# A change to a kernel

A Trainium2 kernel in raw Bass. Each change is traced through the code before it is run; then its result is given, and at the end why.

## The inputs

The reference program's inputs, by name, type and shape:

~~~text
x: float32 [4, 512, 512]
ctx_512: float32 [4, 512, 128]
L0_xattn_W_k: float32 [128, 128]
L0_xattn_b_k: float32 [128]
L0_xattn_ln_gamma: float32 [512]
L0_xattn_ln_beta: float32 [512]
L0_ffn_Wg: float32 [8, 512]
L0_ffn_W1: float32 [8, 352, 512]
L0_ffn_W2: float32 [8, 352, 512]
L0_ffn_W3: float32 [8, 512, 352]
~~~

## The kernel

This version passes the check below. Parts that the changes do not touch are left out, as marked.

~~~python
from contextlib import ExitStack
import numpy as np
import concourse.bass as bass
from concourse import mybir
ALU = mybir.AluOpType
ACT = mybir.ActivationFunctionType
F32, F16, BF16, I32, U32 = mybir.dt.float32, mybir.dt.float16, mybir.dt.bfloat16, mybir.dt.int32, mybir.dt.uint32
AX = mybir.AxisListType
P = 128
B, N, D = 4, 512, 512
C = 128
E, H = 8, 352
T = B * N
TPB = N // P
G = T // P
DC = D // P
HCH = [(0, 128), (128, 128), (256, 96)]
HC = len(HCH)
TOPK = 2
NT = (TOPK * T + E * (P - 1)) // P
# ... lines 21 to 23 left out
NTHR = T // P
W12N, W3N = DC * 2 * H, HC * D
WH = W12N // 2
EARLY = 2
# ... lines 28 to 38 stand in the diff
WSCALE = 2.0 ** 15
def wait(eng, sem, value):
    if isinstance(value, int) and value <= 0:
        return
    eng.wait_ge(sem, value)
def build(nc, x, xT, ctxT, wkT, bk, gamma, beta, wgT, w12, w3, out):
    ctx = ExitStack()
    with ctx:
        def sb(name, shape, dt=F32):
            return ctx.enter_context(nc.sbuf_tensor(name, shape, dt))
        def sem(name):
            return ctx.enter_context(nc.semaphore(name))
# ... lines 51 to 54 left out
        wst = [Wp[:, (e + 1) * 2 * W12N:(e + 2) * 2 * W12N].bitcast(F32) for e in range(E)]
        stage = sb("stage", [P, DC * N + T])
        w3p = [stage[:, o:o + W3N].bitcast(F16) for o in (0, DC * N)]
        xT_s = stage[:, 0:DC * N]
        ctx_s = stage[:, DC * N:DC * N + T]
        wjunk = Wp[:, 0:WH].bitcast(BF16)
        x_s = [W3[:, g * D:(g + 1) * D] if g < G - TPB else stage[:, DC * N + (g - G + TPB) * D:DC * N + (g - G + TPB + 1) * D]
               for g in range(G)]
        wk_s = sb("wk_s", [P, C])
        bk_s = sb("bk_s", [P, 1])
        wg_s = sb("wg_s", [P, DC, E])
        gam_s = sb("gam_s", [P, N])
        beta_s = sb("beta_s", [P, N])
        ng_s = sb("ng_s", [P, 3, ROW])
        kv_s = sb("kv_s", [P, N])
        kvg_s = sb("kvg_s", [P, N])
        kvj_s = sb("kvj_s", [P, TPB, C])
        G_s = sb("G_s", [P, C])
        oT_s = sb("oT_s", [P, N])
        prod_s = sb("prod_s", [P, N])
        L_s = sb("L_s", [P, 2, N])
# ... lines 76 to 82 left out
        ones16 = sb("ones16", [P, P], F16)
        iota = sb("iota", [P, P])
        thr = sb("thr", [P, NTHR])
        tok1 = sb("tok1", [P, G])
# ... lines 87 to 91 left out
        spare_v = sb("spare_v", [1, 16])
# ... lines 93 to 119 left out
        einv = sb("einv", [P, 2])
        xsum = sb("xsum", [P, 2])
        xneg = sb("xneg", [P, 2])
        ssq = sb("ssq", [P, 2])
# ... lines 124 to 130 stand in the diff
        edl = sb("edl", [P, G])
        wden = sb("wden", [P, G])
        wrow = sb("wrow", [P, G, 4])
        oh = sb("oh", [P, G, TOPK, E], F16)
# ... lines 135 to 139 left out
        pick = sb("pick", [P, TPB * TOPK, E])
# ... lines 141 to 146 left out
        csum = sb("csum", [P, B, E], F16)
# ... lines 148 to 150 left out
        posi = sb("posi", [P, G * TOPK], I32)
        qi = sb("qi", [P, G * TOPK], I32)
        ri = sb("ri", [P, G * TOPK], I32)
        qf = sb("qf", [P, G * TOPK], F16)
        rf = sb("rf", [P, G * TOPK], F16)
        steps8 = sb("steps8", [P, P, TPB * TOPK], F16)
        tok16 = sb("tok16", [P, G, TOPK], F16)
# ... lines 158 to 162 left out
        COLS = TPB * TOPK
        oh_r = xT_s[:, 0:P * COLS].bitcast(F16).rearrange("p (a r c) -> p a r c", r=P, c=COLS)
        oh_c = xT_s[:, P * COLS:2 * P * COLS].bitcast(F16).rearrange("p (a r c) -> p a r c", r=P, c=COLS)
        cmp_t = beta_s[:, 0:NQ * E].rearrange("p (t e) -> p t e", e=E)
# ... lines 167 to 172 left out
        hT = [n_s[:, k, 0:HC * P].bitcast(F16).rearrange("p (k c m) -> p k (c m)", k=2, m=P) for k in range(2)]
        ym = [oT_s[:, :], kvj_s[:, :, :].rearrange("p a n -> p (a n)")]
        wm = sb("wm", [P, 2])
        wsel = sb("wsel", [P, 2])
# ... lines 177 to 183 stand in the diff
        s_xT = sem("s_xT")
        s_xl = [sem(f"s_xl{g}") for g in range(G)]
        s_w = [sem(f"s_wl{i}") for i in range(E)]
        s_w3 = [sem(f"s_w3_{i}") for i in range(E)]
        s_wq, s_wqp, s_wsum, s_wmax, s_wrs, s_wsc, s_wrec, s_winv = [
            sem(n) for n in ("s_wq", "s_wqp", "s_wsum", "s_wmax", "s_wrs", "s_wsc", "s_wrec", "s_winv")]
        s_hi, s_lo, s_raw = sem("s_hi"), sem("s_lo"), sem("s_raw")
        s_w3q, s_w3qp, s_w3s, s_w3r, s_w3sc, s_w3rec, s_yinv, s_yt = [
            sem(n) for n in ("s_w3q", "s_w3qp", "s_w3s", "s_w3r", "s_w3sc", "s_w3rec", "s_yinv", "s_yt")]
        s_w3h, s_w3l = sem("s_w3h"), sem("s_w3l")
        s_stn = [sem(f"s_stn{i}") for i in range(4)]
        s_wst = sem("s_wst")
        s_zr = sem("s_zr")
        s_ngam = sem("s_ngam")
        s_kvp, s_kv, s_kneg, s_kvc, s_kvjp, s_kvj = [sem(n) for n in ("s_kvp", "s_kv", "s_kneg", "s_kvc", "s_kvjp", "s_kvj")]
        s_Gp, s_G, s_op, s_o, s_ogp, s_prod, s_mp, s_msq, s_kvg = [
            sem(n) for n in ("s_Gp", "s_G", "s_op", "s_o", "s_ogp", "s_prod", "s_mp", "s_msq", "s_kvg")]
# ... lines 201 to 213 stand in the diff
        s_sct = sem("s_sct")
        NCONST = 21
        def hold(eng, site, *waits):
            for s, v in waits:
                wait(eng, s, v)
            if all(isinstance(v, int) for _, v in waits):
                return
            if eng is nc.vector or eng.engine == nc.vector.engine:
                eng.memset(spare_v[:, site:site + 1], 0.0)
            else:
                eng.tensor_tensor(spare_p[0:1, site:site + 1], half[0:1, :], half[0:1, :], ALU.add)
        def real(b):
            return 0 <= b < B
# ... lines 227 to 231 left out
        def score_bank(g):
            return bank[2 + g % 3] if g > G - TPB else bank[7]
        def ring_free(eng, q):
            eng.wait_ge(s_eoff, 3)
            eng.wait_ge(s_op, B)
# ... lines 237 to 241 left out
        def _(eng):
# ... lines 243 to 245 left out
            def load_x(g):
                eng.dma_start(x_s[g], xrows[g]).then_inc(s_xl[g], 16)
            def load_xT(b):
                eng.wait_ge(s_op, b)
# ... lines 250 to 268 stand in the diff
            def slot(s):
                g = s + XAHEAD
                if TPB < g < G:
# ... lines 272 to 277 stand in the diff
                if row(s - 1):
                    g = s - 1
                    eng.wait_ge(s_x1, g + 1)
                    eng.dma_start(orows[bass.ds(g, 1)].rearrange("a p d -> (a p) d"), x_s[g]).then_inc(s_xl[g], 16)
                    eng.wait_ge(s_n, g + 1)
                    eng.dma_start(nrows[bass.ds(g, 1), :, 0:D].rearrange("a p d -> (a p) d"), n_t[g % 4]).then_inc(s_stn[g % 4], 16)
            def router_store(part):
                g0, g1 = PART[part], PART[part + 1]
                eng.wait_ge(s_w2, part + 1)
                eng.wait_ge(s_wi, g1 // TPB)
                eng.dma_start(nrows[bass.ds(g0, g1 - g0), :, D:ROW].rearrange("g p k -> p g k"),
                              wrow[:, bass.ds(g0, g1 - g0), :]).then_inc(s_wst, 16)
# ... lines 290 to 297 left out
        def _(eng):
            eng.memset(ones16[:, :], 1.0).then_inc(s_const, 1)
# ... lines 300 to 312 left out
            for dst, step, n, first, mul in ((iota, 1, P, 0, 0), (thr, P, NTHR, 0, 0), (tok1, P, G, 1, 1), (dump1, 0, 1, T + 1, 1),
                                             (ecode, NTHR, E, 0, 0), (epart, 0, E, 0, 1)):
                eng.iota(dst[:, :], [[step, n]], base=first, channel_multiplier=mul,
# ... lines 316 to 324 left out
            def scale(g):
# ... lines 326 to 329 left out
            def norm(g):
                k = g % 2
                eng.wait_ge(s_sq, g + 1)
                eng.tensor_tensor(vd[:, k:k + 1], ssq[:, k:k + 1], inv_d[:, :], ALU.mult).then_inc(s_vd, 1)
                eng.wait_ge(s_vd, g + 1)
                eng.tensor_tensor(vr[:, k:k + 1], vd[:, k:k + 1], eps_x[:, :], ALU.add).then_inc(s_vr, 1)
                eng.wait_ge(s_vr, g + 1)
                wait(eng, s_n, g - 1)
                eng.tensor_tensor(rstd[:, k:k + 1], vr[:, k:k + 1], half[:, :], ALU.pow).then_inc(s_rs, 1)
                hold(eng, 0, (s_rs, g + 1), (s_stn[g % 4], 16 * (g // 4)), (s_nTp, g - 3))
# ... lines 340 to 346 stand in the diff
                cols = bass.ds(b * TPB, TPB)
                eng.wait_ge(s_ti, TPB * (b + 1) + 1)
                pair = slice(b % 2 * TPB, (b % 2 + 1) * TPB)
                eng.tensor_tensor(dlt[:, cols], top[:, pair, 1], top[:, pair, 0], ALU.subtract).then_inc(s_dl, 1)
            def router_weights(part):
                g0, g1 = PART[part], PART[part + 1]
                cols = slice(g0, g1)
                eng.wait_ge(s_ed, part + 1)
                eng.tensor_tensor(wden[:, cols], edl[:, cols], ones[:, 0:g1 - g0], ALU.add).then_inc(s_wd, 1)
                eng.wait_ge(s_wd, part + 1)
                w1 = wrow[:, cols, 0:1].rearrange("p g a -> p (g a)")
                w2 = wrow[:, cols, 1:2].rearrange("p g a -> p (g a)")
                eng.tensor_tensor(w1, wden[:, cols], mone[:, 0:1].to_broadcast([P, g1 - g0]), ALU.pow).then_inc(s_w1, 1)
                eng.wait_ge(s_w1, part + 1)
                eng.tensor_tensor(w2, edl[:, cols], w1, ALU.mult).then_inc(s_w2, 1)
            def first_low():
                eng.wait_ge(s_hi, 1)
                eng.tensor_scalar(wst[0][:, 0:WH], wst[0][:, 0:WH], wscale[:, 0:1], None, ALU.mult).then_inc(s_raw, 1)
                eng.wait_ge(s_raw, 1)
                eng.tensor_tensor(Wp[:, W12N:W12N + WH], wst[0][:, 0:WH], Wp[:, 0:WH], ALU.subtract).then_inc(s_lo, 1)
            def weight_root():
                eng.wait_ge(s_wmax, 1)
                eng.tensor_tensor(wrs[:, :], wsum[:, :], half[:, 0:1].to_broadcast([P, E]), ALU.pow).then_inc(s_wrs, 1)
            def slot(s):
                b = batch_at(s, 3, -2)
                if b is not None:
                    router_gap(b)
                if row(s + 1):
                    scale(s + 1)
                b = batch_at(s, 0, 1)
                if b is not None:
# ... lines 378 to 380 left out
                if s == 13:
                    eng.wait_ge(s_mp, B)
# ... lines 383 to 393 left out
            eng.wait_ge(s_idx, 1)
# ... lines 395 to 409 left out
            eng.tensor_tensor(w3rs[:, :], w3sum[:, :], half[:, 0:1].to_broadcast([P, E]), ALU.pow).then_inc(s_w3r, 1)
            for g in range(G):
                eng.wait_ge(s_xl[g], 32)
            eng.wait_ge(s_idx, 2)
# ... lines 414 to 420 left out
        def _(eng):
            eng.wait_ge(s_const, 5)
            eng.activation(spare_a[:, 0:1], half[:, :], ACT.Exp)
            def kv_evac(b):
# ... lines 425 to 427 left out
                eng.activation(kv_s[:, :], bank[0][:, :], ACT.Identity, bias=bk_s[:, 0:1], accum_out=ksum[:, 0:1]).then_inc(s_kv, 1)
            def kvj_evac(b):
# ... lines 430 to 432 left out
                eng.activation(kvj_s[:, :, :].rearrange("p a n -> p (a n)"), bank[1][:, :], ACT.Copy).then_inc(s_kvj, 1)
            def o_evac(b):
# ... lines 435 to 437 left out
                eng.activation(oT_s[:, :], bank[1][:, :], ACT.Copy).then_inc(s_o, 1)
            def scaled(g):
# ... lines 440 to 443 left out
                eng.activation(L_s[:, k, :], bank[2 + g % 3][:, :], ACT.Copy, scale=alpha[:, k:k + 1]).then_inc(s_T, 1)
            def turned(g):
                eng.wait_ge(s_nTp, g + 1)
                eng.wait_ge(s_scp, g + 1)
                eng.activation(nT_s[:, g % 2, :], bank[6][:, :], ACT.Copy).then_inc(s_nT, 1)
            def weigh(g):
# ... lines 450 to 452 left out
                eng.activation(L_s[:, k, :], L_s[:, k, :], ACT.Exp, scale=-1.0, bias=lmin[:, k:k + 1],
                               accum_out=esum[:, k:k + 1]).then_inc(s_E, 1)
            def spread(g):
                k = g % 2
                eng.wait_ge(s_xn, g + 1)
                wait(eng, s_vd, g - 1)
                wait(eng, s_sq, g)
                eng.activation(junk[:, :], x_s[g], ACT.Square, bias=xneg[:, k:k + 1],
                               accum_out=ssq[:, k:k + 1]).then_inc(s_sq, 1)
            def slot(s):
# ... lines 463 to 470 left out
                if b is not None:
                    kv_evac(b)
                b = batch_at(s, 3, 2)
                if b is not None:
                    kvj_evac(b)
                if row(s - 1):
                    spread(s - 1)
                if row(s + 1):
                    weigh(s + 1)
# ... lines 480 to 489 stand in the diff
                wait(eng, s_w3q, k)
                if k == 0:
                    eng.wait_ge(s_wq, 2 * E)
# ... lines 493 to 498 stand in the diff
                eng.activation(edl[:, g0:g1], dlt[:, g0:g1], ACT.Exp).then_inc(s_ed, 1)
            def squares(k, h):
                eng.wait_ge(s_w[k], 16)
                wait(eng, s_wq, 2 * k + h)
                eng.activation(wjunk, wst[k][:, h * WH:(h + 1) * WH], ACT.Square,
                               accum_out=wsq[:, k, h:h + 1]).then_inc(s_wq, 1)
            def w12_high(k, h):
                if k >= E:
                    return
                eng.wait_ge(s_wsc, 1)
                if k == 0:
                    eng.wait_ge(s_w3q, 2)
                wait(eng, s_lo, 2 * k - 1)
# ... lines 512 to 537 stand in the diff
            eng.activation(spare_a[:, 1:2], half[:, :], ACT.Silu)
            for k in range(4, E):
                w3_square(k)
            def mT_evac(t):
                if t < NT:
                    eng.wait_ge(s_mTp, t + 1)
                    wait(eng, s_bp, t - 1)
                    eng.activation(nTm[t % 2][:, 0:D], bank[5][:, :], ACT.Copy, scale=NSCALE).then_inc(s_mT, 1)
            def w3_high(t, e, c):
                if t < NT:
                    wait(eng, s_yp, t - 1)
                    eng.activation(w3p[t % 2][:, c * D:(c + 1) * D], W3[:, bass.ds(e * W3N + c * D, D)], ACT.Copy,
                                   scale=w3sc[:, bass.ds(e, 1)]).then_inc(s_w3h, 1)
            def tile(t):
                r, e = t % 2, None
                if t < NT:
# ... lines 554 to 556 left out
                    eng.activation(act_a[r], bank[r][:, 0:H], ACT.Silu, scale=winv[:, bass.ds(e, 1)]).then_inc(s_a, 1)
                if t > 0:
                    eng.wait_ge(s_hTp, t)
                    wait(eng, s_yp, t - 2)
                    eng.activation(hT[1 - r][:, 0, :], bank[6][:, 0:HC * P], ACT.Copy).then_inc(s_hT, 1)
# ... lines 562 to 564 left out
                w12_high(t + EARLY, 0)
# ... lines 566 to 569 left out
                w12_high(t + EARLY, 1)
                if t > 0:
# ... lines 572 to 574 left out
                    eng.activation(ym[1 - r], ybank(t - 1)[:, :], ACT.Copy, scale=wm[:, 1 - r:2 - r]).then_inc(s_y, 1)
            eng.wait_ge(s_et, 1)
            eng.wait_ge(s_tab, B)
# ... lines 578 to 581 left out
            w12_high(1, 0)
            w12_high(1, 1)
# ... lines 584 to 587 left out
        def _(eng):
            def centre_keys(b):
                eng.wait_ge(s_kv, b + 1)
                eng.tensor_scalar(kneg[:, :], ksum[:, :], -1.0 / N, None, ALU.mult).then_inc(s_kneg, 1)
                eng.wait_ge(s_kneg, b + 1)
                eng.tensor_scalar(kv_s[:, :], kv_s[:, :], kneg[:, 0:1], None, ALU.add).then_inc(s_kvc, 1)
            def gram_copy(b):
                eng.wait_ge(s_Gp, b + 1)
                wait(eng, s_ogp, b)
                eng.tensor_scalar(G_s[:, :], bank[0][:, 0:C], 1.0 / N, None, ALU.mult).then_inc(s_G, 1)
            def square_in(b):
# ... lines 599 to 601 left out
                eng.tensor_tensor(prod_s[:, :], bank[0][:, :], oT_s[:, :], ALU.mult).then_inc(s_prod, 1)
            def mean_square(b):
                eng.wait_ge(s_mp, b + 1)
                eng.tensor_scalar(msq[:, :], bank[1][:, 0:TPB], N * SEPS * XEPS, None, ALU.add).then_inc(s_msq, 1)
            def x_stats(g):
# ... lines 607 to 609 left out
                hold(eng, 3, (s_bn, g + 1))
                eng.bn_aggr(mv[:, k, :], bn[:, k, :]).then_inc(s_mv, 1)
            def scale_in(g):
# ... lines 613 to 616 left out
                eng.tensor_scalar(va[:, k:k + 1], mv[:, k, 1:2], N * SEPS, msq[:, i:i + 1], ALU.mult, ALU.add).then_inc(s_va, 1)
            def classes(q):
                g0, m = q * TPB, TPB
                i0 = g0 % TPB
                eng.wait_ge(s_ti, g0 + m + 1)
                eng.tensor_copy(wrow[:, g0:g0 + m, 2:4], topi[:, i0:i0 + m, 0:2]).then_inc(s_wi, 1)
                eng.wait_ge(s_wi, q + 1)
                eng.tensor_tensor(oh[:, g0:g0 + m, :, :], wrow[:, g0:g0 + m, 2:4, None].to_broadcast([P, m, TOPK, E]),
                                  iota[:, None, None, 0:E].to_broadcast([P, m, TOPK, E]), ALU.is_equal).then_inc(s_oh, 1)
            def class_sums(q):
                g0 = q * TPB
                eng.wait_ge(s_oh, q + 1)
                with nc.allow_low_precision(reason="whole numbers up to 8"):
                    eng.tensor_reduce(csum[:, q, :], oh[:, g0:g0 + TPB, :, :].rearrange("p g k e -> p e (g k)"), AX.X, ALU.add).then_inc(s_cs, 1)
            def places(q):
                g0, m = q * TPB, TPB
                cols = slice(g0 * TOPK, (g0 + m) * TOPK)
                eng.wait_ge(s_rank, q + 1)
                wait(eng, s_pos, q)
                eng.tensor_tensor(pick[:, 0:m * TOPK, :].rearrange("p (g k) e -> p g k e", k=TOPK), oh[:, g0:g0 + m, :, :],
                                  bank[0][:, 0:m * E].rearrange("p (g e) -> p g e", e=E)[:, :, None, :].to_broadcast([P, m, TOPK, E]),
                                  ALU.mult).then_inc(s_pick, 1)
                eng.wait_ge(s_pick, q + 1)
                with nc.allow_low_precision(reason="whole numbers up to 16384"):
                    eng.tensor_reduce(posi[:, cols], pick[:, 0:m * TOPK, :], AX.X, ALU.add).then_inc(s_pos, 1)
                eng.wait_ge(s_pos, q + 1)
                eng.tensor_scalar(ri[:, cols], posi[:, cols], P - 1, None, ALU.bitwise_and).then_inc(s_rq, 1)
                eng.tensor_scalar(qi[:, cols], posi[:, cols], 7, None, ALU.arith_shift_right).then_inc(s_rq, 1)
                eng.wait_ge(s_rq, 2 * q + 1)
                eng.tensor_copy(rf[:, cols], ri[:, cols]).then_inc(s_rqf, 1)
                eng.wait_ge(s_rq, 2 * q + 2)
                eng.tensor_copy(qf[:, cols], qi[:, cols]).then_inc(s_rqf, 1)
            def columns(q):
                g0, m = q * TPB, TPB
                i0, a = g0 % TPB * TOPK, g0 // TPB % 2
                ring_free(eng, q)
                cols, ring = slice(g0 * TOPK, (g0 + m) * TOPK), slice(i0, i0 + m * TOPK)
                shape = [P, P, m * TOPK]
                eng.wait_ge(s_rqf, 2 * q + 1)
# ... lines 656 to 664 stand in the diff
                eng.wait_ge(s_wsum, 1)
                eng.tensor_tensor(wsum[:, :], wsum[:, :], guard[:, :], ALU.max).then_inc(s_wmax, 1)
            def weight_scale():
                eng.wait_ge(s_wrs, 1)
                eng.tensor_scalar(wscale[:, :], wrs[:, :], WSCALE, None, ALU.mult).then_inc(s_wsc, 1)
                eng.tensor_scalar(winvh[:, :], wrs[:, :], 2.0 ** 7 / (WSCALE * NSCALE), None, ALU.mult).then_inc(s_winv, 1)
                eng.reciprocal(wrec[:, :], wrs[:, :]).then_inc(s_wrec, 1)
                eng.wait_ge(s_wrec, 1)
                eng.tensor_scalar(winv[:, :], wrec[:, :], 1.0 / (WSCALE * NSCALE), None, ALU.mult).then_inc(s_winv, 1)
            def w12_low(k, h):
# ... lines 675 to 678 left out
                cols = slice(h * WH, (h + 1) * WH)
                high = Wp[:, 2 * k * W12N:(2 * k + 1) * W12N]
                low = Wp[:, (2 * k + 1) * W12N:(2 * k + 2) * W12N]
                eng.scalar_tensor_tensor(low[:, cols], wst[k][:, cols], wscale[:, k:k + 1], high[:, cols],
                                         ALU.mult, ALU.subtract).then_inc(s_lo, 1)
            def least(g):
                k = g % 2
                hold(eng, 4, (s_T, g + 1), (s_E, g - 1))
                eng.tensor_tensor_reduce(L_s[:, k, :], L_s[:, k, :], beta_s[:, :], 1.0, 3.0e38, ALU.add, ALU.min,
                                         lmin[:, k:k + 1]).then_inc(s_L, 1)
            def residual(g):
# ... lines 690 to 693 left out
                wait(eng, s_sq, g - 1)
                wait(eng, s_n, g - 1)
                eng.scalar_tensor_tensor(x_s[g], L_s[:, k, :], einv[:, k:k + 1], x_s[g], ALU.mult, ALU.add,
                                         accum_out=xsum[:, k:k + 1]).then_inc(s_x1, 1)
                eng.wait_ge(s_x1, g + 1)
                eng.tensor_scalar(xneg[:, k:k + 1], xsum[:, k:k + 1], -1.0 / D, None, ALU.mult).then_inc(s_xn, 1)
# ... lines 700 to 712 stand in the diff
                b = batch_at(s, 3, 1)
                if b is not None:
                    square_in(b)
                if row(s - 2):
# ... lines 717 to 754 stand in the diff
            eng.tensor_copy(tok16[:, :, :], tok1[:, :, None].to_broadcast([P, G, TOPK])).then_inc(s_eoff, 1)
            eng.tensor_copy(eoff[:, :, :], ecode[:, None, :].to_broadcast([P, TPB, E])).then_inc(s_eoff, 1)
            eng.tensor_tensor(espread[:, :], epart[:, :], ecode[:, :], ALU.subtract).then_inc(s_esp, 1)
# ... lines 758 to 773 stand in the diff
            steps = [0]
            def then(ins):
                steps[0] += 1
                ins.then_inc(s_r, 1)
                eng.wait_ge(s_r, steps[0])
            places(B - 1)
            columns(B - 1)
            eng.wait_ge(s_cntp, 1)
            then(eng.tensor_tensor(cmp_n[:, :, :], bank[1][:, 0:E, None].to_broadcast([P, E, NTHR]),
                                   thr[:, None, :].to_broadcast([P, E, NTHR]), ALU.is_gt))
# ... lines 784 to 788 left out
            then(eng.tensor_tensor_reduce(espread[:, :], start[:, :], emask[:, :], 1.0, 0.0, ALU.mult, ALU.add, qstart[:, :]))
            eng.tensor_scalar(sel[:, :], iota[:, 0:NQ], jcol[:, 0:1], qstart[:, 0:1], ALU.subtract, ALU.is_equal).then_inc(s_sel, 1)
            eng.wait_ge(s_tab, B)
            eng.tensor_copy(tabT[:, :], bank[5][:, 0:P]).then_inc(s_tabT, 1)
            eng.wait_ge(s_gp, 1)
            eng.tensor_scalar(gidx[:, :], bank[6][:, 0:NQ], -1.0, 0.0, ALU.add, ALU.max).then_inc(s_idx, 1)
            then(eng.tensor_scalar(tfree[:, 0:NQ], bank[6][:, 0:NQ], 0.0, dump1[:, 0:1], ALU.is_equal, ALU.mult))
            eng.scalar_tensor_tensor(sidx[:, :], bank[6][:, 0:NQ], -1.0, tfree[:, 0:NQ], ALU.add, ALU.add).then_inc(s_idx, 1)
            then(eng.tensor_tensor(cmp_t, iota[:, 0:NQ, None].to_broadcast([P, NQ, E]),
                                   tend[:, None, :].to_broadcast([P, NQ, E]), ALU.is_ge))
# ... lines 799 to 804 left out
            def w3_scale():
                eng.wait_ge(s_w3r, 1)
                eng.tensor_scalar(w3sc[:, :], w3rs[:, :], WSCALE, None, ALU.mult).then_inc(s_w3sc, 1)
                eng.reciprocal(w3rec[:, :], w3rs[:, :]).then_inc(s_w3rec, 1)
                eng.wait_ge(s_winv, 2)
                eng.scalar_tensor_tensor(yinv[:, :], winv[:, :], 2.0 ** 28, winv[:, :], ALU.mult, ALU.mult).then_inc(s_yt, 1)
                eng.wait_ge(s_yt, 1)
                eng.wait_ge(s_w3rec, 1)
                eng.tensor_tensor(yinv[:, :], yinv[:, :], w3rec[:, :], ALU.mult).then_inc(s_yinv, 1)
            def w3_low(t, e, c):
                r = t % 2
                eng.wait_ge(s_w3h, HC * t + c + 1)
                eng.scalar_tensor_tensor(w3p[r][:, W3N + c * D:W3N + (c + 1) * D], W3[:, bass.ds(e * W3N + c * D, D)],
                                         w3sc[:, bass.ds(e, 1)], w3p[r][:, c * D:(c + 1) * D], ALU.mult, ALU.subtract).then_inc(s_w3l, 1)
            def low_rows(t):
                if t < NT:
                    eng.wait_ge(s_mT, t + 1)
                    eng.scalar_tensor_tensor(nTm[t % 2][:, D:2 * D], bank[5][:, :], NSCALE, nTm[t % 2][:, 0:D], ALU.mult,
                                             ALU.subtract).then_inc(s_ml, 1)
            def tile(t):
                r = t % 2
                if t < NT:
# ... lines 827 to 829 left out
                    eng.tensor_scalar(wsel[:, :], ng[t % 3][:, D + 2:D + 4], ecol[:, t:t + 1], yinv[:, bass.ds(e, 1)],
                                      ALU.is_equal, ALU.mult).then_inc(s_ws, 1)
                    eng.wait_ge(s_ws, t + 1)
                    wait(eng, s_y, t - 1)
                    eng.tensor_tensor_reduce(wmul[:, :], wsel[:, :], ng[t % 3][:, D:D + 2], 1.0, 0.0, ALU.mult, ALU.add,
# ... lines 835 to 838 left out
                if t < NT:
# ... lines 840 to 845 left out
                    eng.scalar_tensor_tensor(hid[r], bank[2 + r][:, 0:H], winvh[:, bass.ds(e, 1)], act_a[r], ALU.mult, ALU.mult).then_inc(s_h, 1)
# ... lines 847 to 859 left out
            w12_low(1, 1)
            eng.wait_ge(s_yinv, 1)
            for t in range(NT + 1):
                tile(t)
# ... lines 864 to 869 stand in the diff
                               skip_group_check=True)
            def rank(q):
                g0, m = q * TPB, TPB
                eng.wait_ge(s_eoff, 3)
                eng.wait_ge(s_oh, q + 1)
                wait(eng, s_cs, q)
                eng.wait_ge(s_prod, B)
                wait(eng, s_pick, q)
                eng.matmul(bank[0][:, 0:m * E], ones16[:, :], eoff[:, 0:m, :].rearrange("p a e -> p (a e)"), start=True, stop=False)
                for a in range(m):
                    for earlier in range(q):
                        eng.matmul(bank[0][:, a * E:(a + 1) * E], ones16[:, :], csum[:, earlier, :], start=False, stop=False,
                                   skip_group_check=True)
                    for k in range(TOPK):
                        if a > 0:
                            eng.matmul(bank[0][:, a * E:m * E], ones16[:, :], oh[:, g0:g0 + m - a, k, :], start=False, stop=False,
                                       skip_group_check=True)
                for k in range(TOPK):
                    mm = eng.matmul(bank[0][:, 0:m * E], below[:, :], oh[:, g0:g0 + m, k, :], start=False, stop=(k == TOPK - 1))
                mm.then_inc(s_rank, 1)
            def counts():
                eng.wait_ge(s_wsum, 1)
                eng.wait_ge(s_cs, B)
                for q in range(B):
                    mm = eng.matmul(bank[1][:, 0:E], ones16[:, :], csum[:, q, :], start=(q == 0), stop=(q == B - 1))
                mm.then_inc(s_cntp, 1)
            def table(q):
# ... lines 897 to 903 stand in the diff
                tabled.append(q)
                mm.then_inc(s_tab, 1)
            def keys(b):
                wait(eng, s_prod, b)
                eng.matmul(bank[0][:, :], wk_s[:, :], ctx_s[:, bass.ds(b * N, N)], start=True, stop=True).then_inc(s_kvp, 1)
# ... lines 909 to 920 left out
            def outs(b):
                eng.wait_ge(s_xT, 16 * (b + 1))
                eng.wait_ge(s_kvj, b + 1)
                for c in range(DC):
                    mm = eng.matmul(bank[1][:, :], kvj_s[:, c, :], xT_s[:, c * N:(c + 1) * N], start=(c == 0), stop=(c == DC - 1))
# ... lines 926 to 941 left out
            def turn_n(g):
                eng.wait_ge(s_n, g + 1)
                wait(eng, s_nT, g)
                for c in range(DC):
                    mm = eng.transpose(bank[6][:, c * P:(c + 1) * P], n_t[g % 4][:, c * P:(c + 1) * P], ident[:, :])
                mm.then_inc(s_nTp, 1)
            def weight_norms():
                eng.wait_ge(s_msq, B)
                eng.wait_ge(s_wq, 2 * E)
                eng.matmul(bank[1][:, 0:2 * E], ones[:, :], wsq[:, :, :].rearrange("p e h -> p (e h)"), start=True, stop=True).then_inc(s_wqp, 1)
# ... lines 952 to 958 stand in the diff
                    mm = eng.matmul(score_bank(g)[:, 0:E], nT_s[:, g % 2, c * P:(c + 1) * P], wg_s[:, c, :], start=(c == 0), stop=(c == DC - 1))
                mm.then_inc(s_scp, 1)
            def slot(s):
                b = batch_at(s, 1, 1)
# ... lines 963 to 965 left out
                if b is not None:
                    turn_keys(b)
                b = batch_at(s, 2, 2)
                if b is not None:
# ... lines 970 to 972 left out
                    if b == 2:
                        eng.wait_ge(s_cin, 16 * 2)
                    keys(b)
                if row(s - 5):
# ... lines 977 to 985 stand in the diff
                b = batch_at(s, 1, 1)
                if b is not None:
                    gram_outs(b)
                if row(s + 3):
                    sims(s + 3)
                b = batch_at(s, 0, 1)
                if b is not None:
                    outs(b)
                if row(s - 3):
                    turn_n(s - 3)
                if s == 13:
                    weight_norms()
# ... lines 998 to 1004 stand in the diff
            warm(ones16[:, :], WARM_SLOT)
            gram(0)
            outs(0)
# ... lines 1008 to 1030 stand in the diff
            eng.matmul(bank[6][:, 0:NQ], tabT[:, :], sel[:, :], start=True, stop=True).then_inc(s_gp, 1)
            warm(oh[:, :, :, :].rearrange("p g k e -> p (g k e)"), WARM_GATHER, 7)
            def turn_rows(t):
                if t < NT:
# ... lines 1035 to 1047 left out
            def tile(t):
# ... lines 1049 to 1067 left out
                if t > 0:
# ... lines 1069 to 1072 left out
                    for c, (h0, n) in enumerate(HCH):
                        h_high, h_low = [hT[1 - r][0:n, k, c * P:(c + 1) * P] for k in range(2)]
                        w_high, w_low = [w3p[1 - r][0:n, k * W3N + c * D:k * W3N + (c + 1) * D] for k in range(2)]
                        for k, (h_, w_) in enumerate(((h_high, w_high), (h_low, w_high), (h_high, w_low))):
                            mm = eng.matmul(ybank(t - 1)[:, :], h_, w_, start=(c == 0 and k == 0),
# ... lines 1078 to 1084 stand in the diff
            turn_rows(0)
            for t in range(NT + 1):
                tile(t)
def kernel(x, ctx_512, L0_xattn_W_k, L0_xattn_b_k, L0_xattn_ln_gamma, L0_xattn_ln_beta, L0_ffn_Wg, L0_ffn_W1, L0_ffn_W2, L0_ffn_W3):
    import concourse.bacc as bacc
    from concourse.bass_utils import run_bass_kernel_spmd
    def chunks(a):
        return np.ascontiguousarray(a.reshape(-1, P, a.shape[-1]).transpose(1, 0, 2))
    x = np.asarray(x)
    w1, w2, w3 = np.asarray(L0_ffn_W1), np.asarray(L0_ffn_W2), np.asarray(L0_ffn_W3)
    w12 = np.stack([w1.transpose(0, 2, 1), w2.transpose(0, 2, 1)], axis=2)
    w3t = w3.transpose(0, 2, 1)
    arrays = {
        "x": np.ascontiguousarray(x.reshape(T, D)),
        "xT": np.stack([chunks(x[b].T).reshape(P, DC * N) for b in range(B)]),
        "ctxT": np.ascontiguousarray(np.asarray(ctx_512).reshape(T, C).T),
        "wkT": np.ascontiguousarray(np.asarray(L0_xattn_W_k).T),
        "bk": np.asarray(L0_xattn_b_k).reshape(P, 1),
        "gamma": np.asarray(L0_xattn_ln_gamma).reshape(1, N),
        "beta": np.asarray(L0_xattn_ln_beta).reshape(1, N),
        "wgT": chunks(np.asarray(L0_ffn_Wg).T),
        "w12": np.stack([chunks(w12[e].reshape(D, 2 * H)).reshape(P, DC * 2 * H) for e in range(E)]),
# ... lines 1107 to 1109 left out
    aps = [nc.dram_tensor(f"in_{k}", v.shape, F32, kind="ExternalInput").ap() for k, v in arrays.items()]
# ... lines 1111 to 1113 left out
    return r.results[0]["out_0"][:T].reshape(B, N, D)
~~~

## The check

Each version is built for the chip and then run in the instruction-level simulator with its race detector on. The run must end, and the outputs must be finite and agree with the reference within bounds. A version can fail by a data race, a semaphore race, a deadlock, NaN or inf, wrong values, a read of memory that it has not written, or a refusal by the build. The simulator fills memory that was never written with NaN and refuses most reads of bytes that still belong to an earlier tile. The race detector takes semaphore waits and drains, with what follows from them, as order. Queue order serves between TensorE's matmuls and transposes, except in the row-tile case below; on another engine it does not order a compute instruction's write after an earlier compute instruction's read, whatever the distance. It also counts as data races, when nothing orders them, two engines on one PSUM bank and 32-partition quadrant, reads included; two matmuls from different row tiles of one tiling mode into one bank and quadrant; and two Pool instructions in which different Q7 cores both read or both write the same 16 partitions, the cores being counted from each operand's start partition. A wait on an engine's compute instruction covers its earlier compute instructions. Most reads of SBUF or PSUM bytes last written under another tensor's name are refused, padding included.

## Change 1, to the kernel above

~~~diff
--- before.py
+++ after.py
@@ -28,11 +28,11 @@
 XAHEAD = 8
 FIRST = -3
 W3_ORDER = (4, 5, 6, 7, 0, 1, 2, 3)
-W3_LOAD_SLOT = (9, 10, 11, 12, 13, 14, 15, 16)
+W3_LOAD_SLOT = (11, 12, 13, 14, 14, 15, 15, 16)
 WARM_GATHER = 20
-WARM_DRAIN = 16
+WARM_DRAIN = 6
 WARM_SLOT = 8
-WARM_LATE = 20
+WARM_LATE = 12
 WARM_START = 30
 PART = (0, G - TPB, G)
 NSCALE = 2.0 ** 10
@@ -124,7 +124,6 @@
         vd = sb("vd", [P, 2])
         vr = sb("vr", [P, 2])
         rstd = sb("rstd", [P, 2])
-        sc = sb("sc", [P, E])
         top = sb("top", [P, 2 * TPB, 8])
         topi = sb("topi", [P, TPB, 8], U32)
         dlt = sb("dlt", [P, G])
@@ -177,7 +176,9 @@
         wmul = sb("wmul", [P, 2])
         s_const = sem("s_const")
         s_key = sem("s_key")
+        s_bk = sem("s_bk")
         s_gam = sem("s_gam")
+        s_beta = sem("s_beta")
         s_cin = sem("s_cin")
         s_ctx1 = sem("s_ctx1")
         s_zst = sem("s_zst")
@@ -201,13 +202,13 @@
         s_dl, s_ed, s_wd, s_w1, s_w2, s_wi = [sem(n) for n in ("s_dl", "s_ed", "s_wd", "s_w1", "s_w2", "s_wi")]
         s_bn, s_mv, s_va, s_al, s_S, s_T, s_L, s_E, s_ei, s_x1 = [
             sem(n) for n in ("s_bn", "s_mv", "s_va", "s_al", "s_S", "s_T", "s_L", "s_E", "s_ei", "s_x1")]
-        s_xn, s_sq, s_vd, s_vr, s_rs, s_n, s_nTp, s_nT, s_scp, s_sc, s_top, s_ti = [
-            sem(n) for n in ("s_xn", "s_sq", "s_vd", "s_vr", "s_rs", "s_n", "s_nTp", "s_nT", "s_scp", "s_sc", "s_top", "s_ti")]
+        s_xn, s_sq, s_vd, s_vr, s_rs, s_n, s_nTp, s_nT, s_scp, s_top, s_ti = [
+            sem(n) for n in ("s_xn", "s_sq", "s_vd", "s_vr", "s_rs", "s_n", "s_nTp", "s_nT", "s_scp", "s_top", "s_ti")]
         s_r = sem("s_r")
         s_oh, s_cs, s_rank, s_cntp, s_pick, s_pos, s_rq, s_rqf, s_ohp, s_ohr, s_ohc, s_tab, s_sel, s_tabT, s_gp, s_et, s_eoff, s_esp, s_jcol = [
             sem(n) for n in ("s_oh", "s_cs", "s_rank", "s_cntp", "s_pick", "s_pos", "s_rq", "s_rqf", "s_ohp", "s_ohr", "s_ohc", "s_tab",
                              "s_sel", "s_tabT", "s_gp", "s_et", "s_eoff", "s_esp", "s_jcol")]
-        s_idx = sem("s_idx")
+        s_idx, s_ohn = sem("s_idx"), sem("s_ohn")
         s_ng = [sem(f"s_ng{i}") for i in range(3)]
         s_mTp, s_mT, s_ml, s_ap, s_a, s_bp, s_h, s_hTp, s_hT, s_hl, s_yp, s_y, s_ws, s_wm = [
             sem(n) for n in ("s_mTp", "s_mT", "s_ml", "s_ap", "s_a", "s_bp", "s_h", "s_hTp", "s_hT", "s_hl", "s_yp", "s_y", "s_ws", "s_wm")]
@@ -250,19 +251,20 @@
                 eng.dma_start(xT_s, xT[bass.ds(b, 1)].rearrange("a p n -> p (a n)")).then_inc(s_xT, 16)
             def load_w12(e):
                 eng.dma_start(wst[e], w12[e]).then_inc(s_w[e], 16)
-            for dst, src in ((wk_s[:, :], wkT), (ctx_s[:, 0:N], ctxT[:, 0:N]), (bk_s[:, :], bk)):
+            eng.dma_start(bk_s[:, :], bk).then_inc(s_bk, 16)
+            for dst, src in ((wk_s[:, :], wkT), (ctx_s[:, 0:N], ctxT[:, 0:N])):
                 eng.dma_start(dst, src).then_inc(s_key, 16)
             eng.dma_start(xT_s, xT[0]).then_inc(s_xT, 16)
             eng.dma_start(gam_s[:, :], gamma.to_broadcast([P, N])).then_inc(s_gam, 16)
             load_x(0)
             load_w12(0)
-            eng.dma_start(beta_s[:, :], beta.to_broadcast([P, N])).then_inc(s_gam, 16)
+            eng.dma_start(beta_s[:, :], beta.to_broadcast([P, N])).then_inc(s_beta, 16)
             load_x(1)
             eng.dma_start(ctx_s[:, N:2 * N], ctxT[:, N:2 * N]).then_inc(s_ctx1, 16)
             load_x(2)
             eng.dma_start(wg_s[:, :, :], wgT).then_inc(s_cin, 16)
+            load_x(3)
             load_w12(1)
-            load_x(3)
             load_xT(1)
             load_x(4)
             eng.dma_start(ctx_s[:, 2 * N:T], ctxT[:, 2 * N:T]).then_inc(s_cin, 16)
@@ -272,6 +274,8 @@
                     if g >= G - TPB:
                         eng.wait_ge(s_kvp, g - (G - TPB) + 1)
                     load_x(g)
+                if s % 2 == 0 and 2 <= s // 2 + 3 < E:
+                    load_w12(s // 2 + 3)
                 b = batch_at(s, 0, 2)
                 if b is not None:
                     load_xT(b)
@@ -340,7 +344,7 @@
                 eng.tensor_scalar(n_t[g % 4], x_s[g], xneg[:, k:k + 1], rstd[:, k:k + 1], ALU.add, ALU.mult).then_inc(s_n, 1)
             def gamma_keys(b):
                 eng.wait_ge(s_kvc, b + 1)
-                wait(eng, s_ngam, 2)
+                wait(eng, s_ngam, 1)
                 wait(eng, s_S, TPB * b)
                 eng.tensor_tensor(kvg_s[:, :], kv_s[:, :], gam_s[:, :], ALU.mult).then_inc(s_kvg, 1)
             def router_gap(b):
@@ -480,10 +484,10 @@
                 b = batch_at(s, 0, 1)
                 if b is not None:
                     o_evac(b)
-                if s in (13, 14):
-                    w3_square(s - 13)
-                if s in (15, 16):
-                    w12_high(0, s - 15)
+                if s in (14, 15):
+                    w3_square(s - 14)
+                if s == 16:
+                    w12_high(0, 0)
             def w3_square(k):
                 e = W3_ORDER[k]
                 eng.wait_ge(s_w3[e], 16)
@@ -493,6 +497,12 @@
                 if k > 1:
                     eng.wait_ge(s_x1, G)
                 eng.activation(w3junk[k > 1], W3[:, e * W3N:(e + 1) * W3N], ACT.Square, accum_out=w3sq[:, e:e + 1]).then_inc(s_w3q, 1)
+            def number(q):
+                eng.wait_ge(s_ohp, q + 1)
+                for i in range(TPB):
+                    cols = slice(i * TOPK, (i + 1) * TOPK)
+                    eng.activation(oh_r[:, q % 2, :, cols], oh_r[:, q % 2, :, cols], ACT.Copy,
+                                   scale=tok1[:, q * TPB + i:q * TPB + i + 1]).then_inc(s_ohn, 1)
             def router_exp(part):
                 g0, g1 = PART[part], PART[part + 1]
                 eng.wait_ge(s_dl, g1 // TPB)
@@ -512,26 +522,26 @@
                 eng.activation(Wp[:, 2 * k * W12N + h * WH:2 * k * W12N + (h + 1) * WH], wst[k][:, h * WH:(h + 1) * WH],
                                ACT.Copy, scale=wscale[:, k:k + 1]).then_inc(s_hi, 1)
             def weight_loads(n):
-                if n % 2 == 0 and 2 <= (n + 6) // 2 < E:
-                    e = (n + 6) // 2
-                    eng.dma_start(wst[e], w12[e]).then_inc(s_w[e], 16)
-                if n in W3_LOAD_SLOT:
-                    e = W3_ORDER[W3_LOAD_SLOT.index(n)]
+                for e in [e for e, at in zip(W3_ORDER, W3_LOAD_SLOT) if at == n]:
                     if e < TPB:
                         for g in range(e * W3N // D, (e + 1) * W3N // D):
                             eng.wait_ge(s_xl[g], 32)
                         eng.wait_ge(s_n, (e + 1) * W3N // D)
                     eng.dma_start(W3[:, e * W3N:(e + 1) * W3N], w3[e]).then_inc(s_w3[e], 16)
-            eng.wait_ge(s_key, 16 * 3)
+            eng.wait_ge(s_bk, 16)
             kv_evac(0)
             kvj_evac(0)
             o_evac(0)
             for s in range(FIRST, G + 1):
                 slot(s)
             turned(G - 3)
+            number(0)
             turned(G - 2)
             router_exp(0)
             turned(G - 1)
+            number(1)
+            w12_high(0, 1)
+            number(2)
             w3_square(2)
             w3_square(3)
             router_exp(1)
@@ -656,9 +666,10 @@
                 eng.tensor_tensor(oh_r[:, a, :, ring], steps8[:, :, ring], rf[:, None, cols].to_broadcast(shape), ALU.is_equal).then_inc(s_ohp, 1)
                 eng.wait_ge(s_rqf, 2 * q + 2)
                 eng.tensor_tensor(oh_c[:, a, :, ring], steps8[:, :, ring], qf[:, None, cols].to_broadcast(shape), ALU.is_equal).then_inc(s_ohc, 1)
-                eng.wait_ge(s_ohp, q + 1)
-                eng.tensor_tensor(oh_r[:, a, :, ring], oh_r[:, a, :, ring],
-                                  tok16[:, g0:g0 + m, :].rearrange("p g k -> p (g k)")[:, None, :].to_broadcast(shape), ALU.mult).then_inc(s_ohr, 1)
+                if q == B - 1:
+                    eng.wait_ge(s_ohp, q + 1)
+                    eng.tensor_tensor(oh_r[:, a, :, ring], oh_r[:, a, :, ring],
+                                      tok16[:, g0:g0 + m, :].rearrange("p g k -> p (g k)")[:, None, :].to_broadcast(shape), ALU.mult).then_inc(s_ohr, 1)
             def weight_sums():
                 eng.wait_ge(s_wqp, 1)
                 eng.tensor_reduce(wsum[:, :], bank[1][:, 0:2 * E].rearrange("p (e h) -> p e h", h=2), AX.X, ALU.add).then_inc(s_wsum, 1)
@@ -700,13 +711,10 @@
             def chosen(g):
                 b, i = g // TPB, g % TPB
                 eng.wait_ge(s_scp, g + 3)
-                eng.wait_ge(s_ti, g + 1)
-                eng.tensor_copy(sc[:, :], score_bank(g)[:, 0:E]).then_inc(s_sc, 1)
-                hold(eng, 5, (s_sc, g + 2))
                 wait(eng, s_dl, b - 1)
-                eng.max(top[:, g % (2 * TPB), :], sc[:, :]).then_inc(s_top, 1)
-                hold(eng, 6, (s_top, g + 1))
-                eng.max_index(topi[:, i, :], top[:, g % (2 * TPB), :], sc[:, :]).then_inc(s_ti, 1)
+                eng.max(top[:, g % (2 * TPB), :], score_bank(g)[:, 0:E]).then_inc(s_top, 1)
+                eng.wait_ge(s_top, g + 1)
+                eng.max_index(topi[:, i, :], top[:, g % (2 * TPB), :], score_bank(g)[:, 0:E]).then_inc(s_ti, 1)
             def slot(s):
                 if row(s):
                     scale_in(s)
@@ -717,38 +725,32 @@
                     residual(s - 2)
                 if row(s + 2):
                     x_stats(s + 2)
-                if s == 13:
-                    places(0)
-                if s == 14:
-                    columns(0)
-                if s == 15:
-                    places(1)
-                if s == 16:
-                    columns(1)
                 b = batch_at(s, 0, 1)
                 if b is not None:
                     centre_keys(b)
                 b = batch_at(s, 2, 1)
-                if b is not None:
+                if b:
                     gram_copy(b)
                 if row(s - 6):
                     chosen(s - 6)
                 if s == 14:
                     weight_sums()
-                if s == 15:
-                    weight_scale()
                 b = batch_at(s, 1, -2)
                 if b is not None:
                     classes(b)
                     class_sums(b)
                 if row(s):
                     least(s)
+                if s == 15:
+                    places(0)
+                if s == 16:
+                    weight_scale()
+                    columns(0)
                 b = batch_at(s, 3, 1)
                 if b is not None:
                     mean_square(b)
             eng.memset(spare_v[:, 12:13], 0.0).then_inc(s_scp, 1)
             eng.memset(spare_v[:, 13:14], 0.0).then_inc(s_scp, 1)
-            eng.memset(spare_v[:, 14:15], 0.0).then_inc(s_sc, 1)
             eng.memset(spare_v[:, 15:16], 0.0).then_inc(s_ti, 1)
             eng.wait_ge(s_const, NCONST)
             eng.tensor_copy(steps8[:, :, :], iota[:, :, None].to_broadcast([P, P, TPB * TOPK])).then_inc(s_eoff, 1)
@@ -758,16 +760,20 @@
             eng.wait_ge(s_esp, 1)
             eng.tensor_tensor_reduce(espread[:, :], espread[:, :], emask[:, :], 1.0, 0.0, ALU.mult, ALU.add, jcol[:, :]).then_inc(s_jcol, 1)
             centre_keys(0)
-            eng.wait_ge(s_gam, 16 * 2)
+            eng.wait_ge(s_gam, 16)
             eng.tensor_scalar(gam_s[:, :], gam_s[:, :], -1.0, None, ALU.mult).then_inc(s_ngam, 1)
+            gram_copy(0)
+            eng.wait_ge(s_beta, 16)
             eng.tensor_scalar(beta_s[:, :], beta_s[:, :], -1.0, None, ALU.mult).then_inc(s_ngam, 1)
             for s in range(FIRST + 1, G + 2):
                 slot(s)
+            places(1)
             chosen(G - 4)
+            columns(1)
+            chosen(G - 3)
             places(2)
-            chosen(G - 3)
+            chosen(G - 2)
             columns(2)
-            chosen(G - 2)
             chosen(G - 1)
             classes(3)
             class_sums(3)
@@ -864,6 +870,7 @@
         @block.tensor
         def _(eng):
             tabled = []
+            wide = steps8[:, :, :].rearrange("p a c -> p (a c)")[:, 0:3 * P]
             def warm(moving, times, home=5):
                 for _ in range(times):
                     eng.matmul(bank[home][:, P:P + moving.shape[-1]], ones16[:, :], moving, start=home != 5 or not tabled, stop=True,
@@ -897,7 +904,10 @@
                 g0, m = q * TPB, TPB
                 i0, a = g0 % TPB * TOPK, g0 // TPB % 2
                 eng.wait_ge(s_ohc, q + 1)
-                eng.wait_ge(s_ohr, q + 1)
+                if q < B - 1:
+                    eng.wait_ge(s_ohn, TPB * (q + 1))
+                else:
+                    eng.wait_ge(s_ohr, 1)
                 for c in range(m * TOPK):
                     mm = eng.matmul(bank[5][:, 0:P], oh_c[:, a, :, i0 + c], oh_r[:, a, :, i0 + c], start=(q == 0 and c == 0),
                                     stop=(q == B - 1 and c == m * TOPK - 1), skip_group_check=True)
@@ -952,7 +962,7 @@
             def router(g):
                 eng.wait_ge(s_nT, g + 1)
                 if score_bank(g) is bank[7]:
-                    eng.wait_ge(s_sc, g + 1)
+                    eng.wait_ge(s_ti, g + 1)
                 else:
                     eng.wait_ge(s_T, G)
                 for c in range(DC):
@@ -977,9 +987,12 @@
                     if s == 5:
                         eng.wait_ge(s_cin, 16 * 2)
                     router(s - 5)
-                warm(ones16[:, :], WARM_SLOT if s < 11 else WARM_LATE)
-                if s in (12, 14):
-                    rank((s - 12) // 2)
+                if s < 11:
+                    warm(ones16[:, :], WARM_SLOT)
+                else:
+                    warm(wide, WARM_LATE)
+                if s == 12:
+                    rank(0)
                 b = batch_at(s, 2, 1)
                 if b:
                     squares(b)
@@ -998,7 +1011,7 @@
             eng.wait_ge(s_const, 1)
             warm(ones16[:, :], WARM_START)
             eng.wait_ge(s_const, NCONST)
-            eng.wait_ge(s_key, 16 * 3)
+            eng.wait_ge(s_key, 16 * 2)
             keys(0)
             warm(ones16[:, :], 2 * WARM_SLOT)
             turn_keys(0)
@@ -1008,23 +1021,23 @@
             for s in range(FIRST, G):
                 slot(s)
             router(G - 5)
-            warm(ones16[:, :], WARM_DRAIN)
+            rank(1)
+            warm(wide, WARM_DRAIN)
             turn_n(G - 3)
+            router(G - 4)
+            warm(wide, WARM_DRAIN)
+            turn_n(G - 2)
+            router(G - 3)
+            rank(2)
+            turn_n(G - 1)
+            router(G - 2)
             table(0)
-            router(G - 4)
-            turn_n(G - 2)
-            rank(2)
-            router(G - 3)
-            warm(ones16[:, :], WARM_DRAIN)
-            turn_n(G - 1)
+            router(G - 1)
             table(1)
-            router(G - 2)
-            warm(ones16[:, :], WARM_DRAIN)
-            router(G - 1)
-            warm(ones16[:, :], WARM_DRAIN)
             rank(3)
             counts()
             table(2)
+            warm(wide, WARM_DRAIN)
             table(3)
             eng.wait_ge(s_sel, 1)
             eng.wait_ge(s_tabT, 1)
@@ -1078,7 +1091,7 @@
                                             stop=(c == HC - 1 and k == 2))
                     mm.then_inc(s_yp, 1)
             eng.wait_ge(s_w3q, E)
-            eng.wait_ge(s_sc, G + 1)
+            eng.wait_ge(s_ti, G + 1)
             eng.matmul(bank[4][:, 0:E], ones[:, :], w3sq[:, :], start=True, stop=True).then_inc(s_w3qp, 1)
             eng.wait_ge(s_et, 1)
             eng.wait_ge(s_idx, 2)
~~~

### Trace

1. Hunks in order.
 - Constants: W3_LOAD_SLOT (11,12,13,14,14,15,15,16); WARM counts.
 - `sc`, `s_sc` removed; `s_bk`, `s_beta`, `s_ohn` added.
 - Sync: `bk` on `s_bk`, `beta` on `s_beta`, `load_x(3)` earlier, w12 loads 2..7 in sync `slot`.
 - Pool: `gamma_keys` waits `s_ngam` 1, not 2.
 - ACT: w3 squares at 14, 15; `w12_high(0,0)` at 16, `(0,1)` in the tail; new `number(q)` on `oh_r`; several w3 loads per slot.
 - DVE: the `oh_r` multiply only for q = 3; `chosen` reads the score bank directly; `gram_copy(0)`, `places`, `columns`, `weight_scale` moved.
 - PE: `wide` warm operand into bank 5; `table` waits `s_ohn`; `router` and the bank 4 matmul wait `s_ti`; tail reordered.

2. Input semaphores. `s_key` now gets 2 × 16 and PE waits `16 * 2`, the full sum, so no partial count can pass. ACT waits `s_bk` 16 before `kv_evac(0)` reads `bk_s`. DVE waits `s_gam` 16 before scaling gamma and `s_beta` 16 before scaling beta. Every count equals what is posted.

3. Is beta scaled before `least(0)` reads it? The old path ran through `s_ngam` 2, kvg, sims and `s_T`. With `s_ngam` 1 that path covers gamma only, and the Trainium skill says a same-engine read-after-write on VectorE needs a semaphore. DVE slot -2 runs `x_stats(0)` after the beta scaling, and its `hold(eng, 3, (s_bn, g + 1))` waits on a later DVE instruction, which covers beta. `least(0)` comes in slot 0. `gamma_keys` reads only `gam_s`, whose increment is the first of the two on one in-order queue.

4. `gram_copy(0)` before the loop. `batch_at(s, 2, 1)` gave b = 0 at s = -2; `if b:` now skips it, so it runs once. It waits `s_Gp` 1. PE `gram(0)` precedes the PE loop and needs key centring and ACT's `kvj_evac(0)`, neither of which needs beta.

5. w12 loads. s = -2, 0, 2, 4, 6, 8 give e = 2..7, each once. The sync range must start at -3, because x row 5 is loaded at s + 8 = 5. Could a square wait on a load that is stuck behind sync? At sync slot 8 the preceding store waits are for row 6 (`s_n` 7), fed by ACT's `spread(6)` at slot 7. The old code issued the last load on ACT itself at n = 8, so no square of e = 7 can precede ACT slot 8. The square calls are left out; the printed dependencies show no cycle. The destinations `wst[2..7]` are unwritten at that time.

6. w3 loads. n = 14 issues e = 7 and 0, n = 15 issues 1 and 2, n = 16 issues 3. For e = 3 the waits are `s_xl[9..11]` 32 and `s_n` 12; the stores happen by sync slot 12. e >= 4 starts at column 6144, past x rows 0..11. Squares k = 0, 1 use e = 4, 5, loaded at 11, 12.

7. `chosen` on PSUM. `max` has one PSUM input; `max_index` takes `top` from SBUF and scores from PSUM. The Trainium skill allows VectorE one PSUM tensor input and exempts the value-load/find-index pair from even that limit. `hold` with integers returns right after its waits, so replacing it by `wait_ge(s_top, g + 1)` changes nothing.
 Is bank 7 rewritten under a read? The memset gives `s_ti` = 1 and `chosen(g)` leaves g + 2. `router(g)` waits g + 1, hence `chosen(g-1)` finished. g = 0: 1, met by the memset; g = 12: 13, `chosen(11)`. Rows 13, 14, 15 use banks 3, 4, 2 after `s_T` 16. The later bank 4 matmul waits `s_ti` 17, which is `chosen(15)`. The bank 7 warm follows `s_tabT`.
 The removed `s_ti` wait in `chosen` also guarded `top`: slot g % 8 was read by `max_index(g-8)`, and `s_scp` from `router(g)` carries the bank-7 waits up to row 12. Pool's read of `top` is guarded by `s_dl`. The `topi` read in `classes` is covered by its own `s_wi` wait.

8. `number(q)`. It waits `s_ohp` q + 1, then four Copies scale `oh_r[:, q % 2, :, 2i:2i+2]` by `tok1[:, 4q + i]`. Since `i0` is always 0, these are the eight ring columns, in the order of `tok16`. Values reach at most 1536 for q <= 2, exact in fp16. `tok1` is written by Pool; DVE waited `s_const` NCONST before `s_ohp`, so ACT inherits that order.
 `table(q)` waits `s_ohn` 4, 8, 12 for q = 0, 1, 2 and `s_ohr` 1 for q = 3, exactly what is posted. `columns(2)` reuses half 0; the rest of `ring_free` is left out, but the function is unchanged, and a wait on `s_tab` there would cover `number(0)` through `table(0)`.

9. Does the new tail deadlock? Followed by engine:
 - DVE slot 15 `places(0)` needs `rank(0)`, PE slot 12, which needs `s_oh` 1 (DVE slot 9) and `s_prod` 4 (slot 11).
 - DVE slot 16: `chosen(10)` needs `router(10)`, PE slot 15. `weight_scale` needs Pool's root, fed from slot 14. `columns(0)` follows.
 - ACT slot 16: `spread(15)` needs `residual(15)`, DVE slot 17; `w12_high(0,0)` needs `s_wsc`, DVE slot 16. DVE 16 does not need ACT 16.
 - PE: `router(11)` needs `chosen(10)`; `rank(1)` needs `s_pick` 1 and `s_oh` 2; then `turn_n(13)`.
 - DVE 17: `chosen(11)`, `classes(2)` at `s_ti` 13. Then `places(1)`, `chosen(12)`, `columns(1)`.
 - ACT: `turned(13)`, `number(0)` from `columns(0)`, `turned(14)` after PE `router(12)` and `turn_n(14)`.
 - PE: `router(13)`, `rank(2)` on `s_pick` 2, `turn_n(15)` on `s_nT` 15, `router(14)`, `table(0)` on `s_ohn` 4.
 - DVE: `chosen(13)`, `places(2)`, `chosen(14)`, `columns(2)` after `table(0)`.
 - ACT: `turned(15)`, `number(1)`. PE: `router(15)`, `table(1)` on `s_ohn` 8.
 - DVE: `chosen(15)`, `classes(3)`. PE: `rank(3)`, `counts`, `table(2)` on `number(2)`, then `table(3)` after DVE `columns(3)`.
 Each wait points to something already reachable.

10. Where `first_low` sits in Pool's queue is left out. It needs `s_hi` 1, now at ACT slot 16 instead of 15, and that needs `s_vd` 14 through `spread(15)`. A call after Pool's slots would be safe; an earlier one cannot be excluded from the print.

11. `w12_high(0,1)` in the tail reads the second half of `wst[0]`; `first_low` alters only the first half. Its output columns WH..2·WH are not touched by `first_low`, which writes from W12N. `high(1,0)` lies over the first half of `wst[0]` and waits `s_lo` 1. The order of `s_hi` increments is unchanged.

12. `wide` is 384 fp16 columns, so bank 5 is written at 128..511, within one 512-column bank. `steps8` is written by DVE ahead of `centre_keys(0)`, and PE's early waits on DVE results cover it before slot 11. Before `table(0)` the warms use start=True; the only warm into bank 5 after it, between tables 2 and 3, uses start=False, so the table bits in columns 0..127 are kept. `tabT` is read after `s_tab` 4, with no later warm into bank 5.

13. Nothing found fails on the printed lines. The riskiest new access is ACT's in-place scaling of `oh_r`, closed by `s_ohp` before it and `eng.wait_ge(s_ohn, TPB * (q + 1))` after it; second is the direct bank 7 read, closed by `eng.wait_ge(s_ti, g + 1)` in `router`. Residual doubt lies in the unseen place of `first_low` and the rest of `ring_free`. The forecast is a pass.

Verdict before the run: it passes the check (chance of passing: 82 in 100).

### Result

The version passed the check. It also gave the right result on a Trainium2 chip.

## Why change 1 passed

A near version failed with a semaphore race:

~~~text
SemaphoreRace: DVE (I-3857) increments semaphore 221:s_ohr from 12 to 13 and is not ordered after PE (I-6801)'s wait for it >= 12, which can be met by Activation (I-1220) (incremented it to 9), Activation (I-1221) (incremented it to 10), Activation (I-1222) (incremented it to 11), Activation (I-1223) (incremented it to 12) and also by Activation (I-1220) (incremented it to 9), Activation (I-1221) (incremented it to 10), Activation (I-1222) (incremented it to 11) and this update: on hardware the wait may pass after either.
~~~

From that version to this one:

~~~diff
--- before.py
+++ after.py
@@ -209,5 +209,5 @@
             sem(n) for n in ("s_oh", "s_cs", "s_rank", "s_cntp", "s_pick", "s_pos", "s_rq", "s_rqf", "s_ohp", "s_ohr", "s_ohc", "s_tab",
                              "s_sel", "s_tabT", "s_gp", "s_et", "s_eoff", "s_esp", "s_jcol")]
-        s_idx = sem("s_idx")
+        s_idx, s_ohn = sem("s_idx"), sem("s_ohn")
         s_ng = [sem(f"s_ng{i}") for i in range(3)]
         s_mTp, s_mT, s_ml, s_ap, s_a, s_bp, s_h, s_hTp, s_hT, s_hl, s_yp, s_y, s_ws, s_wm = [
@@ -503,5 +503,5 @@
                     cols = slice(i * TOPK, (i + 1) * TOPK)
                     eng.activation(oh_r[:, q % 2, :, cols], oh_r[:, q % 2, :, cols], ACT.Copy,
-                                   scale=tok1[:, q * TPB + i:q * TPB + i + 1]).then_inc(s_ohr, 1)
+                                   scale=tok1[:, q * TPB + i:q * TPB + i + 1]).then_inc(s_ohn, 1)
             def router_exp(part):
                 g0, g1 = PART[part], PART[part + 1]
@@ -905,5 +905,8 @@
                 i0, a = g0 % TPB * TOPK, g0 // TPB % 2
                 eng.wait_ge(s_ohc, q + 1)
-                eng.wait_ge(s_ohr, min(TPB * (q + 1), TPB * (B - 1) + 1))
+                if q < B - 1:
+                    eng.wait_ge(s_ohn, TPB * (q + 1))
+                else:
+                    eng.wait_ge(s_ohr, 1)
                 for c in range(m * TOPK):
                     mm = eng.matmul(bank[5][:, 0:P], oh_c[:, a, :, i0 + c], oh_r[:, a, :, i0 + c], start=(q == 0 and c == 0),
~~~

The easiest place to break was the handoff of `oh_r` to PE. ACT's `number(q)` now scales it for q = 0 to 2, while DVE still scales it for q = 3. In this version each of the two semaphores of this handoff has one posting engine. `number` brings `s_ohn` to 4, 8, 12, and `table(q)` waits `eng.wait_ge(s_ohn, TPB * (q + 1))`. DVE posts a single 1 to `s_ohr`, met by `eng.wait_ge(s_ohr, 1)`.

In the near version both engines posted to `s_ohr`. The wait was `min(TPB * (q + 1), TPB * (B - 1) + 1)`, so 4, 8, 12, 13. The message names DVE (I-3857) taking the count from 12 to 13 and PE (I-6801)'s wait for 12, likely that of `table(2)`. ACT's 9, 10, 11 plus the DVE increment also reach 12. `columns(3)` has no printed wait on `number(2)`. PE could then read ring columns 6 and 7 before ACT (I-1223) had scaled them, and the token table would take 1s (not run).

The race comes from the message. The rule behind it is that an increment which a wait did not count, but which can stand in for one that it counted, must be ordered after that wait or after the increments that the wait counted. The counts come from the code.

The trace in hindsight. Step 8 decided it: it matched `s_ohn` 4, 8, 12 and `s_ohr` 1 with what each engine posts, though it did not say that sharing one semaphore would break table 2's wait. Step 4's "gave b = 0 at s = -2" and the slot numbers 9 and 11 in step 9 rest on `batch_at`, which is left out; step 8's cover of the ring's reuse and step 9's "after `table(0)`" rest on the left-out rest of `ring_free`. The pass settles step 10's open place of `first_low` and those `ring_free` doubts for the simulator's check. The chip run adds a right result but proves no ordering.

To carry over. When part of a producer's work moves to another engine, list which engines post to the consumer's semaphore, and check that a later post from one cannot stand in for a missing post from the other; a correct total is not enough.
